# A change to a kernel

A Trainium2 kernel in raw Bass. Each change is traced through the code before it is run; then its result is given, and at the end why.

## The inputs

From the reference program:

~~~python
kernel_name = 'mk_decoder_postln_d1_seqx_r8_c9b5de'
~~~

The reference program's inputs, by name, type and shape:

~~~text
x: float32 [2, 512, 128]
ctx_1024: float32 [2, 32, 128]
L0_attn_Wq: float32 [128, 128]
L0_attn_bq: float32 [128]
L0_attn_Wk: float32 [128, 128]
L0_attn_bk: float32 [128]
L0_attn_Wv: float32 [128, 128]
L0_attn_bv: float32 [128]
L0_attn_Wo: float32 [128, 128]
L0_attn_bo: float32 [128]
L0_attn_rel_key: float32 [256, 8]
L0_xattn_ln_g: float32 [128]
L0_xattn_ln_b: float32 [128]
L0_xattn_Wq: float32 [128, 1024]
L0_xattn_Wkv: float32 [128, 2048]
L0_xattn_Wm: float32 [128, 1024]
L0_xattn_Wo: float32 [1024, 128]
L0_xattn_bo: float32 [128]
L0_ffn_wg: float32 [128, 8]
L0_ffn_W: float32 [8, 128, 128]
L0_ffn_b: float32 [8, 128]
~~~

## The kernel

This version passes the check below. Parts that the changes do not touch are left out, as marked.

~~~python
from contextlib import ExitStack
import concourse.bass as bass
from concourse import mybir
from concourse.alu_op_type import AluOpType as ALU
F32 = mybir.dt.float32
F32R = mybir.dt.float32r
BF16 = mybir.dt.bfloat16
ACT = mybir.ActivationFunctionType
AX = mybir.AxisListType
P = 128
NB, S, E = 2, 512, 128
T = S // P
EPS = 1e-5
NEG = -1e30
H, HD, REL = 16, 8, 256
QI = P // H
GI = 32
GT = GI // QI
G = S // GI
WIN = S - QI
TW = WIN + GI
SCALE_A = HD ** -0.5
def chunks(g):
    return -(-GI * (g + 1) // P)
TR0 = [sum(chunks(k) for k in range(g)) for g in range(G + 1)]
NTR = TR0[G]
assert NTR % 4 == 0
XD, M = 64, 32
NP = 8
KEYS = S + M
KH = KEYS // 2
NU = NP * T
SCALE_B = XD ** -0.5
NE, CAP = 8, NB * S // 8
EXPERT_BANKS = (0, 2, 6)
TT = NB * T
PREP_1 = (1, 3, 5, 7)
SETUP = (9, 11, 13)
WO_0, LN_0, APPLY_0, LN_1, APPLY_1, XN_0 = 17, 18, 20, 21, 23, 24
PIECES_0 = (25, 26, 27, 28)
LNS = ((0, "attention"), (0, "inner"), (1, "attention"), (1, "inner"), (0, "memories"), (1, "memories"))
LN_MORE = 2 * T + 1
LN_BEGIN, LN = 2 * T + 1, 3 * T + 1
N_LOADS_A, N_LOADS_B = 5, 9
OWN = (slice(0, XD), slice(XD, 2 * XD))
OTHER = OWN[::-1]
TOKENS = (slice(0, S), slice(M, KEYS))
MEMORIES = (slice(S, KEYS), slice(0, M))
MEM, Q, K, V = range(4)
A_PJ, V_PJ, G_PJ = 7, 10, 2
A_Q, A_K = 3, 6
V_MEM = 6
def decoder_layer(nc, x, ctx, wq, bq, wk, bk, wv, bv, wo, bo, rel, ln_g, ln_b, xwq, xwkv, xwm, xwo, xbo,
                  wg, we, be, out):
    with ExitStack() as stack:
        def sb(name, shape, dt=F32):
            return stack.enter_context(nc.sbuf_tensor(name, shape, dt))
        def sem(name):
            return stack.enter_context(nc.semaphore(name))
        ident = sb("ident", [P, P])
        ones_row = sb("ones_row", [1, P])
        ones_bf = sb("ones_bf", [P, P], BF16)
        before = sb("before", [P, P], BF16)
        head_mask = sb("head_mask", [P, H])
        quad_mask = sb("quad_mask", [P, 4])
        power = sb("power", [P, TT])
        rank = sb("rank", [P, NE])
        wqkv = sb("wqkv", [P, 3, E])
        wo_sb = sb("wo_sb", [P, E])
        bcols = sb("bcols", [P, 5])
        rows = sb("rows", [1, 3, E])
        rel_sb = sb("rel_sb", [P, REL // P, HD])
        rel_ext = sb("rel_ext", [HD, TW + QI])
        toep = sb("toep", [P, TW])
        xwo_sb = sb("xwo_sb", [P, NP, E])
        ctx_sb = sb("ctx_sb", [NB * M, E])
        ctxT = sb("ctxT", [P, NB * M])
        wg_sb = sb("wg_sb", [P, NE])
        we_sb = sb("we_sb", [P, NE, E])
        weT = sb("weT", [P, NE, E])
        be_sb = sb("be_sb", [NE, E])
        x_sb = [sb(f"x_sb{b}", [P, T, E]) for b in range(NB)]
        xT = sb("xT", [P, S])
        qT = [sb(f"qT{b}", [P, S]) for b in range(NB)]
        kT = [sb(f"kT{b}", [P, S]) for b in range(NB)]
        v_sb = [sb(f"v_sb{b}", [P, T, E]) for b in range(NB)]
        q_rep = sb("q_rep", [NB * QI * HD, H, S])
        q_heads = [sb(f"q_heads{k}", [P, GI, H]) for k in range(2)]
        q_pos = [sb(f"q_pos{k}", [P, GI, H]) for k in range(2)]
        prob_a = [sb(f"prob_a{k}", [P, GT, S]) for k in range(2)]
# ... lines 91 to 101 left out
        x2 = sb("x2", [P, TT, E])
# ... lines 103 to 115 left out
        x2T = sb("x2T", [P, TT * P])
        lg = sb("lg", [P, TT, NE])
        ex = sb("ex", [P, TT, NE])
        cand = sb("cand", [P, TT, NE])
        chosen = sb("chosen", [P, TT, NE])
        chosen_bf = sb("chosen_bf", [P, TT, NE], BF16)
        coef = sb("coef", [P, TT, NE])
        tok = sb("tok", [P, 5, TT])
        coefT = sb("coefT", [NE, TT * P])
        parts = [probT_a[:, k, :].rearrange("p (e n) -> p e n", n=E) for k in range(3)]
        y_out = sb("y_out", [P, TT, E])
        q_scratch = nc.dram_tensor("q_scratch", (NB, P, S), F32, kind="Internal").ap()
        bank = stack.enter_context(nc.psum_tensor("bank", [P, 8, 512], F32))
        ld_x, ld_q, ld_rel, ld_a, ld_b = [sem("ld_x0"), sem("ld_x1")], sem("ld_q"), sem("ld_rel"), sem("ld_a"), sem("ld_b")
        ld_pair = [sem("ld_pair0"), sem("ld_pair1")]
        sc_w, sc_r = sem("scratch_written"), sem("q_rep_loaded")
        g_const, v_set, pe_set, a_set = sem("g_const"), sem("v_set"), sem("pe_set"), sem("a_set")
        ld_toep = sem("toeplitz_loaded")
        pe_prep, v_prep, a_prep = sem("pe_prep"), sem("v_prep"), sem("a_prep")
        g_build = sem("g_build")
        pe_sa, v_maxa, a_expa, v_rca, v_na = sem("pe_scores_a"), sem("v_max_a"), sem("a_exp_a"), sem("v_recip_a"), sem("v_norm_a")
        pe_tra, v_eva, a_eva, pe_pva, v_oa = sem("pe_transposed_a"), sem("v_evac_a"), sem("a_evac_a"), sem("pe_pv_a"), sem("v_out_a")
        pe_wo, v_za, v_zb, v_ln, g_pow = sem("pe_wo"), sem("v_resid_a"), sem("v_resid_b"), sem("v_ln"), sem("g_pow")
        pe_xn, a_xn = sem("pe_xn"), sem("a_xn")
        pe_pj, a_pj, v_pj, g_pj = sem("pe_proj"), sem("a_proj"), sem("v_proj"), sem("g_proj")
        pe_sb, v_maxb, a_expb, v_rcb, v_nb, g_nb = sem("pe_scores_b"), sem("v_max_b"), sem("a_exp_b"), sem("v_recip_b"), sem("v_norm_b"), sem("g_norm_b")
        pe_trb, v_evb, v_evm, a_evb, pe_pvb, a_ob = sem("pe_transposed_b"), sem("v_evac_b"), sem("v_evac_mem"), sem("a_evac_b"), sem("pe_pv_b"), sem("a_out_b")
        pe_wob = sem("pe_wo_b")
        pe_m, v_m, a_m = sem("pe_moe"), sem("v_moe"), sem("a_moe")
# ... lines 145 to 150 left out
        def stand_alone(eng, name):
            eng.sem_inc(passed[name])
        block = stack.enter_context(nc.Block())
        @block.sync
        def _(sp):
            sp.dma_start(x_sb[0][:], x_rows[0]).then_inc(ld_x[0], 16)
            sp.dma_start(wqkv[:, 0, :], wq).then_inc(ld_q, 16)
            sp.dma_start(bcols[:, 0:1], bq.rearrange("(p a) -> p a", a=1)).then_inc(ld_q, 16)
            sp.dma_start(wqkv[:, 1, :], wk).then_inc(ld_a, 16)
            sp.dma_start(wqkv[:, 2, :], wv).then_inc(ld_a, 16)
            sp.dma_start(bcols[:, 1:2], bk.rearrange("(p a) -> p a", a=1)).then_inc(ld_a, 16)
            sp.dma_start(rows[:, 0, :], bv.rearrange("(a n) -> a n", a=1)).then_inc(ld_a, 16)
            sp.dma_start(rows[:, 1, :], bo.rearrange("(a n) -> a n", a=1)).then_inc(ld_a, 16)
            for b in range(NB):
                sp.wait_ge(a_prep, b + 1)
                sp.dma_start(q_scratch[b], qT[b][:]).then_inc(sc_w, 16)
                sp.wait_ge(sc_w, 16 * (b + 1))
                for i in range(b * QI, (b + 1) * QI):
                    sp.dma_start(q_rep[HD * i:HD * (i + 1), :, :],
                                 q_scratch[b].rearrange("(h d) i -> d h i", d=HD)).then_inc(sc_r, 16)
                if b == 0:
                    sp.dma_start(x_sb[1][:], x_rows[1]).then_inc(ld_x[1], 16)
                    sp.dma_start(wo_sb[:], wo).then_inc(ld_b, 16)
                    sp.dma_start(xwo_sb[:], xwo.rearrange("(c p) n -> p c n", p=P)).then_inc(ld_b, 16)
                    sp.dma_start(rows[:, 2, :], xbo.rearrange("(a n) -> a n", a=1)).then_inc(ld_b, 16)
                    sp.dma_start(bcols[:, 2:3], ln_g.rearrange("(p a) -> p a", a=1)).then_inc(ld_b, 16)
                    sp.dma_start(bcols[:, 3:4], ln_b.rearrange("(p a) -> p a", a=1)).then_inc(ld_b, 16)
                    sp.dma_start(ctx_sb[:], ctx.rearrange("b m e -> (b m) e")).then_inc(ld_b, 16)
                    sp.dma_start(wg_sb[:], wg).then_inc(ld_b, 16)
                    sp.dma_start(we_sb[:], we.rearrange("e f h -> f e h")).then_inc(ld_b, 16)
                    sp.dma_start(be_sb[:], be).then_inc(ld_b, 16)
            def load_pair(p, k):
                for j, src in enumerate((xwq[:, bass.ds(p * P, P)], xwkv[:, bass.ds(p * P, P)],
                                         xwkv[:, bass.ds(p * P + NP * P, P)], xwm[:, bass.ds(p * P, P)])):
                    sp.dma_start(w_pair[k][:, j, :], src).then_inc(ld_pair[k], 16)
            load_pair(0, 0)
            load_pair(1, 1)
            for b in range(NB):
                with sp.Fori(1 - b, NP // 2) as r:
                    for k in range(2):
                        sp.wait_ge(pe_pj, r * 8 + (b * 4 * NP + 4 * (k - 1)))
                        load_pair(r * 2 + k, k)
            for n in range(NB):
                sp.wait_ge(v_lnm, LN_MORE * (n + 1))
                sp.dma_start(out_rows[:, T * n:T * (n + 1), :], y_out[:, T * n:T * (n + 1), :]).then_inc(st_out, 16)
            sp.wait_ge(st_out, 16 * NB)
        @block.gpsimd
        def _(pool):
            def masked(out, base, mult, pattern, op, fill, n):
                pool.wait_ge(g_const, n)
                pool.affine_select(out=out, in_=out, compare_op=op, fill=fill, base=base, pattern=pattern,
                                   channel_multiplier=mult).then_inc(g_const, 1)
            pool.memset(ident[:], 0.0).then_inc(g_const, 1)
            masked(ident[:], 0, 1, [[-1, P]], ALU.not_equal, 1.0, 1)
            pool.memset(head_mask[:], 1.0).then_inc(g_const, 1)
            masked(head_mask[:], 0, 1, [[-HD, H]], ALU.is_ge, 0.0, 3)
            masked(head_mask[:], HD - 1, -1, [[HD, H]], ALU.is_ge, 0.0, 4)
            pool.memset(toep[:], 0.0).then_inc(g_const, 1)
            masked(toep[:], WIN - QI * HD, 1, [[-1, TW]], ALU.is_ge, NEG, 6)
            for k in range(2):
                pool.memset(q_pos[k][:], 0.0).then_inc(g_const, 1)
            pool.memset(ones_row[:], 1.0).then_inc(g_const, 1)
            for k in range(2):
                masked(q_pos[k][:].rearrange("p (t i) h -> p t i h", i=QI), -QI * HD, 1,
                       [[0, GT], [-1, QI], [0, H]], ALU.not_equal, 1.0, 9)
            pool.memset(power[:], -0.5).then_inc(g_const, 1)
            pool.memset(ones_bf[:], 1.0).then_inc(g_const, 1)
            pool.memset(before[:], 1.0).then_inc(g_const, 1)
            masked(before[:], -1, -1, [[1, P]], ALU.is_ge, 0.0, 15)
            pool.iota(rank[:], [[-1, NE]], base=NE, channel_multiplier=0, allow_small_or_imprecise_dtypes=True).then_inc(g_const, 1)
            def build(gg):
                k, b, g = gg % 2, gg // G, gg % G
                if g == 0:
                    pool.wait_ge(a_prep, b + 1)
                if gg >= 2:
                    pool.wait_ge(pe_sa, GT * (gg - 1))
                cols = qT[b][:, GI * g:GI * (g + 1)].unsqueeze(2).broadcast_to([P, GI, H])
                pool.tensor_tensor(q_heads[k][:], cols, head_mask[:].unsqueeze(1).broadcast_to([P, GI, H]),
                                   ALU.mult).then_inc(g_build, 1)
                if g == 0:
                    pool.wait_ge(sc_r, 16 * QI * (b + 1))
                if b > 0:
                    pool.wait_ge(g_build, 2 * gg + 1)
                n = QI * HD
                part = slice(n * b, n * (b + 1))
                rep = q_rep[part, :, GI * g:GI * (g + 1)].rearrange("p h (t i) -> p t i h", i=QI)
                pick = head_mask[part, QI * b:QI * (b + 1)].unsqueeze(1).unsqueeze(3).broadcast_to([n, GT, QI, H])
                pool.tensor_tensor(q_pos[k][0:n].rearrange("p (t i) h -> p t i h", i=QI), rep, pick,
                                   ALU.mult).then_inc(g_build, 1)
                if b > 0:
                    pool.wait_ge(g_build, 2 * gg + 2)
            def rsqrt(n):
                pool.wait_ge(v_ln, LN * n + LN_BEGIN)
                pool.tensor_tensor(rstd[:, 0:T], var_eps[:, 0:T], power[:, 0:T], ALU.pow).then_inc(g_pow, 1)
                pool.wait_ge(g_pow, n + 1)
            def normalise(u, i):
                pool.wait_ge(v_rcb, u * 2 + 1)
                stand_alone(pool, "pool")
                row = prob_b[i][:, 0, :]
                pool.tensor_scalar(row, row, stat_b[:, 2, 0:1], 1.0, ALU.mult,
                                   ALU.mult).then_inc(g_nb, 1)
# ... lines 252 to 257 left out
            def split_q(pg, k):
                pool.wait_ge(a_pj, pg * A_PJ + A_Q)
                for h in range(2):
                    if h == 1:
                        pool.wait_ge(g_pj, pg * G_PJ + 1)
                    stand_alone(pool, "pool")
                    pool.tensor_tensor(q_low[k][OWN[h], h, :], q_raw[OWN[h], :], q_high[k][OWN[h], h, :].bitcast(F32),
                                       ALU.subtract).then_inc(g_pj, 1)
                pool.wait_ge(g_pj, pg * G_PJ + 2)
            def unit(pg, k, it, slot=None):
                u = pg * 4 + it
                if slot != NB * NU - 1:
                    normalise(u + 1, 1 - it % 2)
                if it == 1 and (slot is None or slot < NB * NU - T):
                    pool.wait_ge(g_nb, u + 2)
                    split_q(pg + 1, 1 - k)
                if slot in (0, 1):
                    rsqrt(2 + slot)
                if slot == NU:
                    rsqrt(4)
# ... lines 278 to 289 left out
            for t in range(TT):
                part = parts[t % 3]
                pool.wait_ge(a_part, 4 * (t + 1))
                pool.tensor_tensor(part[:, 0:2, :], part[:, 0:2, :], part[:, 2:4, :], ALU.add).then_inc(g_sum, 1)
                pool.wait_ge(g_sum, 2 * t + 1)
                pool.tensor_tensor(part[:, 0, :], part[:, 0, :], part[:, 1, :], ALU.add).then_inc(g_sum, 1)
                if t == 5 or t == TT - 1:
                    b = int(t == TT - 1)
                    pool.wait_ge(v_lnm, LN_MORE * b + T + 1)
                    pool.tensor_tensor(rstd[:, T * b:T * (b + 1)], var_eps[:, T * b:T * (b + 1)],
                                       power[:, 0:T], ALU.pow).then_inc(g_powf, 1)
        @block.scalar
        def _(act):
            def copy(out, in_, done):
                act.activation(out, in_, ACT.Copy).then_inc(done, 1)
            act.dma_start(rel_sb[:], rel.rearrange("(c p) d -> p c d", p=P)).then_inc(ld_rel, 16)
            act.wait_ge(pe_set, 1)
            r_cols = bank[0:HD, 0, 0:REL]
            copy(rel_ext[:, REL:2 * REL], r_cols, a_set)
            act.activation(rel_ext[:, 0:REL], r_cols[:, 0:1].broadcast_to([HD, REL]), ACT.Copy).then_inc(a_set, 1)
            rest = TW + QI - 2 * REL
            act.activation(rel_ext[:, 2 * REL:], r_cols[:, REL - 1:REL].broadcast_to([HD, rest]), ACT.Copy).then_inc(a_set, 1)
            def prep_q(b, n):
                act.wait_ge(pe_prep, 4 * b + 2)
                act.activation(qT[b][:], bank[:, n, :], ACT.Identity, bias=bcols[:, 4:5],
                               scale=SCALE_A).then_inc(a_prep, 1)
            def xn_evac(b):
                act.wait_ge(pe_xn, b + 1)
                act.activation(xnT[b][:], bank[:, 7, :], ACT.Identity, bias=bcols[:, 3:4],
                               scale=bcols[:, 2:3]).then_inc(a_xn, 1)
            def exp_a(gg, t):
                act.wait_ge(v_maxa, GT * gg + t + 1)
                n = GI * (gg % G + 1)
                act.activation(prob_a[gg % 2][:, t, 0:n], bank[:, t, 0:n], ACT.Exp,
                               bias=stat_a[:, 0, gg % 2, t:t + 1], scale=1.0,
                               accum_out=stat_a[:, 1, gg % 2, t:t + 1]).then_inc(a_expa, 1)
            def piece(pg, k, j):
                act.wait_ge(pe_pj, pg * 4 + (j + 1))
                if j == Q:
                    act.activation(q_raw[:], bank[:, 7, :], ACT.Copy, scale=SCALE_B).then_inc(a_pj, 1)
                    for h in range(2):
                        act.activation(q_high[k][OWN[h], h, :], bank[OWN[h], 7, :], ACT.Copy,
                                       scale=SCALE_B).then_inc(a_pj, 1)
                if j == K:
                    copy(k_raw[:], bank[:, 7, :], a_pj)
                    for h in range(2):
                        copy(k_split[k][OWN[h], h, TOKENS[h]], bank[OWN[h], 7, :], a_pj)
                if j == V:
                    copy(v_pair[k][:], bank[:, 7, :].rearrange("p (t n) -> p t n", n=P), a_pj)
            def exp_b(u, h, i):
                act.wait_ge(v_maxb, u * 2 + (h + 1))
                act.activation(prob_b[i][:, h, :].rearrange("p (c n) -> p c n", c=2), bank[:, 2 * h:2 * h + 2, 0:KH],
                               ACT.Exp, bias=stat_b[:, 0, h:h + 1], scale=1.0,
                               accum_out=stat_b[:, 1, h:h + 1]).then_inc(a_expb, 1)
            act.wait_ge(v_set, 1)
            prep_q(0, 4)
            act.wait_ge(a_set, 3)
            act.wait_ge(g_const, 7)
            for i in range(QI):
                act.dma_start(toep[HD * i:HD * (i + 1), :],
                             rel_ext[:, QI - 1 - i:QI - 1 - i + TW]).then_inc(ld_toep, 16)
            for t in range(GT):
                exp_a(0, t)
            for gg in range(NB * G):
                if gg == PREP_1[1]:
                    prep_q(1, 7)
                if gg in SETUP:
                    n = SETUP.index(gg)
                    act.wait_ge(pe_set, n + 2)
                    if n < 2:
                        copy(weT[:, 4 * n:4 * n + 4, :], bank[:, 7, :].rearrange("p (e f) -> p e f", f=E), a_set)
                    else:
                        copy(ctxT[:], bank[:, 7, 0:NB * M], a_set)
                if gg == XN_0:
                    act.wait_ge(ld_b, 16 * N_LOADS_B)
                    xn_evac(0)
                if gg in PIECES_0[Q:]:
# ... lines 367 to 369 left out
                for t in range(GT):
# ... lines 371 to 375 left out
                    if t < chunks(gg % G) and n % 2 == 1:
                        rows_n = min(P, GI * (gg % G + 1) - P * t)
                        act.wait_ge(pe_tra, n + 1)
                        copy(probT_a[0:rows_n, t, :], bank[0:rows_n, 5, :], a_eva)
            def unit(pg, k, it, slot=None):
                u = pg * 4 + it
                last = slot == NB * NU - 1
                act.wait_ge(pe_trb, u * 2 + 2)
                copy(probT_b[1][:], bank[:, 5, :].rearrange("p (c n) -> p c n", n=P), a_evb)
                if not last:
                    exp_b(u + 1, 0, 1 - it % 2)
                    exp_b(u + 1, 1, 1 - it % 2)
                act.wait_ge(pe_pvb, u + 1)
                p = slot // T % NP if slot is not None else pg - pg_row[0]
                copy(outT_b[:, bass.ds(p, 1), it * P:(it + 1) * P], bank[:, 6, 0:P].unsqueeze(1), a_ob)
                if it != 2 and (slot is None or slot < NB * NU - T):
                    piece(pg + 1, 1 - k, (Q, K, None, V)[it])
                if slot == 3:
                    xn_evac(1)
# ... lines 395 to 398 left out
                    unit(b * NP, 0, it, b * NU + it)
                with act.Fori(0, NP // 2 - 1) as r:
                    for k in (1, 0):
                        for it in range(T):
                            unit(r * 2 + (b * NP + 2 - k), k, it)
                for it in range(T):
                    unit(b * NP + NP - 1, 1, it, b * NU + NU - T + it)
            for b in range(NB):
                act.wait_ge(pe_m, 2 * b + 1)
                copy(x2T[:, b * S:(b + 1) * S], bank[:, b, :], a_m)
            act.wait_ge(v_m, 2)
            act.activation(ex[:], lg[:], ACT.Exp).then_inc(a_m, 1)
            act.wait_ge(v_m, 10)
            def scaled_parts(t):
                act.wait_ge(pe_y, t + 1)
                if t >= 3:
                    act.wait_ge(v_fin, 2 * (t - 3) + 1)
                for e in range(4):
                    act.activation(parts[t % 3][:, e, :], bank[:, EXPERT_BANKS[t % 3] + 1, e * E:(e + 1) * E], ACT.Copy,
                                   scale=coef[:, t, 4 + e:5 + e]).then_inc(a_part, 1)
            scaled_parts(0)
            act.wait_ge(pe_m, 6)
            for b in range(NB):
                copy(coefT[:, b * S:(b + 1) * S], bank[0:NE, 4 + b, :], a_m)
# ... lines 423 to 425 left out
        def _(pe):
            def transpose_to(out, in_, k=P):
                return pe.transpose(out, in_, ident[0:k, 0:k])
            def add_bias(n, row):
                return pe.matmul(bank[:, n, :], ones_row[:], rows[:, row, :].unsqueeze(1).broadcast_to([1, T, E]),
                                 start=False, stop=True, skip_group_check=True)
            pe.wait_ge(ld_rel, 16)
            pe.wait_ge(g_const, 2)
            for c in range(REL // P):
                last = transpose_to(bank[0:HD, 0, c * P:(c + 1) * P], rel_sb[:, c, :])
            last.then_inc(pe_set, 1)
            def setup(n):
                if n == 0:
                    pe.wait_ge(ld_b, 16 * N_LOADS_B)
                    pe.wait_ge(v_prep, 6)
                else:
                    pe.wait_ge(a_set, n + 3)
                if n < 2:
                    for e in range(4):
                        last = transpose_to(bank[:, 7, e * E:(e + 1) * E], we_sb[:, 4 * n + e, :])
                else:
                    last = transpose_to(bank[:, 7, 0:NB * M], ctx_sb[:], NB * M)
                last.then_inc(pe_set, 1)
            def prep_x(b):
                pe.wait_ge(ld_x[b], 16)
                for t in range(T):
                    last = transpose_to(bank[:, 7, t * P:(t + 1) * P], x_sb[b][:, t, :])
                last.then_inc(pe_prep, 1)
            def prep(b, j, n):
                if j < 2:
                    pe.matmul(bank[:, n, :], wqkv[:, j, :], xT[:], start=True, stop=True).then_inc(pe_prep, 1)
                else:
                    for t in range(T):
                        pe.matmul(bank[:, n, t * E:(t + 1) * E], xT[:, t * P:(t + 1) * P], wqkv[:, 2, :],
                                  start=(t == 0), stop=False, skip_group_check=True)
                    add_bias(n, 0).then_inc(pe_prep, 1)
            def scores_a(gg, t):
                b, g = gg // G, gg % G
                if t == 0:
                    pe.wait_ge(g_build, 2 * (gg + 1))
                if g == 0 and t == 0:
                    pe.wait_ge(v_prep, b * 3 + 2)
                if gg == 0 and t == 0:
                    pe.wait_ge(ld_toep, 16 * QI)
                if gg > 0:
                    pe.wait_ge(a_expa, GT * (gg - 1) + t + 1)
                n = GI * (g + 1)
                first = WIN - (GI * g + QI * t)
                tile = slice(QI * t, QI * (t + 1))
                pe.matmul(bank[:, t, 0:n], q_heads[gg % 2][:, tile, :], kT[b][:, 0:n], start=True, stop=False)
                pe.matmul(bank[:, t, 0:n], q_pos[gg % 2][:, tile, :], toep[:, first:first + n],
                          start=False, stop=True).then_inc(pe_sa, 1)
            def evacuated(n):
                pe.wait_ge((v_eva, a_eva)[n % 2], n // 2 + 1)
            def transposes_a(gg, c):
                g = gg % G
                n = gg // G * NTR + TR0[g] + c
                if c == 0:
                    pe.wait_ge(v_na, GT * (gg + 1))
                if gg == 0 and c == 0:
                    pe.wait_ge(a_prep, 1)
                    pe.wait_ge(v_prep, 3)
                if n >= 2:
                    evacuated(n - 2)
# ... lines 490 to 494 left out
            def pv_a(gg, c):
# ... lines 496 to 499 left out
                if gg == G and c == 0:
                    pe.wait_ge(v_prep, 6)
                rows_n = min(P, GI * (g + 1) - P * c)
                for q in range(4):
# ... lines 504 to 509 left out
            def wo_a(b):
                pe.wait_ge(v_oa, 2 * G * (b + 1))
                for t in range(T):
                    pe.matmul(bank[:, 7, t * E:(t + 1) * E], outT_a[b][:, t * P:(t + 1) * P], wo_sb[:],
                              start=(t == 0), stop=False, skip_group_check=True)
                add_bias(7, 1).then_inc(pe_wo, 1)
            def xn_transposes(b):
                pe.wait_ge(v_ln, LN * (2 * b + 2))
                for t in range(T):
                    last = transpose_to(bank[:, 7, t * P:(t + 1) * P], x1n[:, t, :])
                last.then_inc(pe_xn, 1)
            def piece(pg, k, row, j, n=7, tiles=range(T)):
                first = isinstance(pg, int) and pg == 0
                if j == MEM:
# ... lines 524 to 526 left out
                    pe.matmul(bank[0:M, n, 3 * P:4 * P], memories, w_pair[k][:, 3, :], start=True,
                              stop=True).then_inc(pe_pj, 1)
                if j == Q:
                    if not first:
                        pe.wait_ge(a_pj, pg * A_PJ)
                    pe.matmul(bank[:, n, :], w_pair[k][:, 0, :], xnT[row][:], start=True, stop=True).then_inc(pe_pj, 1)
                if j == K:
                    pe.wait_ge(a_pj, pg * A_PJ + A_Q)
                    pe.matmul(bank[:, n, :], w_pair[k][:, 1, :], xnT[row][:], start=True, stop=True).then_inc(pe_pj, 1)
                if j == V:
                    if tiles[0] == 0:
# ... lines 538 to 541 left out
                    if tiles[-1] == T - 1:
                        last.then_inc(pe_pj, 1)
            def scores_b(pg, k, it, h, u=None):
                if h == 0 and u is not None:
                    pe.wait_ge(a_expb, u * 2 + 1)
                if it == 0 and h == 0:
                    pe.wait_ge(v_pj, pg * V_PJ + V_PJ)
                    pe.wait_ge(g_pj, pg * G_PJ + G_PJ)
                for c in range(2):
                    for q in (q_high, q_low):
                        last = pe.matmul(bank[:, 2 * h + c, 0:KH], q[k][:, h, it * P:(it + 1) * P],
                                         k_split[k][:, h, c * KH:(c + 1) * KH], start=(q is q_high), stop=(q is q_low))
                last.then_inc(pe_sb, 1)
            prep_x(0)
            pe.wait_ge(v_prep, 1)
            pe.wait_ge(ld_q, 2 * 16)
            prep(0, 0, 4)
            pe.wait_ge(ld_a, 16 * N_LOADS_A)
            prep(0, 1, 5)
            pe.wait_ge(g_const, 10)
            prep(0, 2, 6)
            pe.wait_ge(a_set, 3)
            for t in range(GT):
                scores_a(0, t)
            for gg in range(NB * G):
                if gg == PREP_1[0]:
                    prep_x(1)
                if gg == PREP_1[1]:
                    pe.wait_ge(v_prep, 4)
                    prep(1, 0, 7)
                if gg == PREP_1[2]:
                    pe.wait_ge(a_prep, 2)
                    prep(1, 1, 7)
                if gg == PREP_1[3]:
                    pe.wait_ge(v_prep, 5)
                    prep(1, 2, 7)
                if gg in SETUP:
                    setup(SETUP.index(gg))
                if gg == WO_0:
                    pe.wait_ge(a_set, 6)
                    wo_a(0)
                if gg == XN_0:
                    xn_transposes(0)
                if gg in PIECES_0:
                    if gg == PIECES_0[0]:
                        pe.wait_ge(a_xn, 1)
                    if gg == PIECES_0[Q]:
                        pe.wait_ge(v_pj, V_MEM)
                    piece(0, 0, 0, PIECES_0.index(gg))
# ... lines 591 to 594 left out
                if gg == NB * G - 1:
                    pe.wait_ge(v_set, 8)
                    pe.wait_ge(a_expa, NB * G * GT)
                for t in range(GT):
# ... lines 599 to 607 left out
            def wo_b(pairs, tiles):
                for p in pairs:
                    for t in tiles:
                        pe.matmul(bank[:, 7, t * E:(t + 1) * E], outT_b[:, p, t * P:(t + 1) * P],
                                  xwo_sb[:, p, :], start=(p == 0 and t == 0), stop=False, skip_group_check=True)
            def unit(pg, k, row, it, slot=None):
                u = pg * 4 + it
                def next_scores(h):
                    if it < T - 1:
                        scores_b(pg, k, it + 1, h, u)
                    elif slot != NB * NU - 1:
                        scores_b(pg + 1, 1 - k, 0, h, u)
# ... lines 620 to 677 left out
                with pe.Fori(0, NP // 2 - 1) as r:
                    for k in (1, 0):
                        for it in range(T):
                            unit(r * 2 + (b * NP + 2 - k), k, b, it)
                for it in range(T):
                    unit(b * NP + NP - 1, 1, b, it, b * NU + NU - T + it)
            pe.wait_ge(a_ob, NB * NU)
            wo_b((NP - 1, ), range(T))
            add_bias(7, 2).then_inc(pe_wob, 1)
            for b in range(NB):
                pe.wait_ge(v_ln, (len(LNS) - 1 + b) * LN)
                for t in range(T):
                    last = transpose_to(bank[:, b, t * P:(t + 1) * P], x2[:, b * T + t, :])
                last.then_inc(pe_m, 1)
                pe.wait_ge(a_m, b + 1)
                for t in range(b * T, (b + 1) * T):
                    last = pe.matmul(bank[:, 4, t * NE:(t + 1) * NE], x2T[:, t * P:(t + 1) * P], wg_sb[:],
                                     start=True, stop=True)
                last.then_inc(pe_m, 1)
            def experts(t):
                if t >= 3:
                    pe.wait_ge(v_acc, 4 * (t - 2))
                    pe.wait_ge(a_part, 4 * (t - 2))
                for c in range(2):
                    last = pe.matmul(bank[:, EXPERT_BANKS[t % 3] + c, :], x2T[:, t * P:(t + 1) * P],
                                     weT[:, 4 * c:4 * c + 4, :].rearrange("p e f -> p (e f)"), start=True, stop=True)
                last.then_inc(pe_y, 1)
            experts(0)
            pe.wait_ge(v_m, 8)
            pe.wait_ge(g_const, 17)
            for t in range(TT - 1):
                pe.matmul(bank[:, 5, (t + 1) * NE:TT * NE], ones_bf[:],
                          chosen_bf[:, t:t + 1, :].broadcast_to([P, TT - 1 - t, NE]),
                          start=(t == 0), stop=False, skip_group_check=True)
            pe.matmul(bank[:, 5, 0:TT * NE], before[:], chosen_bf[:].rearrange("p t e -> p (t e)"),
                      start=False, stop=True, skip_group_check=True).then_inc(pe_m, 1)
            experts(1)
            pe.wait_ge(v_zb, NB)
            experts(2)
            pe.wait_ge(v_m, 10)
            for t in range(TT):
                last = transpose_to(bank[0:NE, 4 + t // 4, (t % 4) * P:(t % 4 + 1) * P], coef[:, t, :])
            last.then_inc(pe_m, 1)
            pe.wait_ge(a_m, 5)
            for t in range(TT):
                last = pe.matmul(bank[:, 4 + t // 4, (t % 4) * P:(t % 4 + 1) * P], coefT[:, t * P:(t + 1) * P],
                                 be_sb[:], start=True, stop=True)
            last.then_inc(pe_m, 1)
            for t in range(3, TT):
                experts(t)
        @block.vector
        def _(dve):
            dve.wait_ge(ld_q, 2 * 16)
            dve.tensor_scalar(bcols[:, 4:5], bcols[:, 0:1], SCALE_A, None, ALU.mult).then_inc(v_set, 1)
            dve.wait_ge(g_const, 5)
            dve.tensor_reduce(quad_mask[:], head_mask[:].rearrange("p (c q) -> p q c", q=4), AX.X,
                              ALU.add).then_inc(v_set, 1)
            def prep_x(b):
                dve.wait_ge(pe_prep, b * 4 + 1)
                dve.tensor_copy(xT[:], bank[:, 7, :]).then_inc(v_prep, 1)
            def prep_k(b, n):
                dve.wait_ge(pe_prep, b * 4 + 3)
                dve.tensor_scalar(kT[b][:], bank[:, n, :], bcols[:, 1:2], None, ALU.add).then_inc(v_prep, 1)
            def prep_v(b, n):
                dve.wait_ge(pe_prep, b * 4 + 4)
                dve.tensor_copy(v_sb[b][:], bank[:, n, :].rearrange("p (t e) -> p t e", e=E)).then_inc(v_prep, 1)
            def max_a(gg, t):
                dve.wait_ge(pe_sa, GT * gg + t + 1)
                dve.tensor_reduce(stat_a[:, 0, gg % 2, t:t + 1], bank[:, t, 0:GI * (gg % G + 1)], AX.X, ALU.max,
                                  negate=True).then_inc(v_maxa, 1)
            def normalise_a(gg, t):
                dve.wait_ge(a_expa, GT * gg + t + 1)
                dve.reciprocal(stat_a[:, 2, gg % 2, t:t + 1], stat_a[:, 1, gg % 2, t:t + 1]).then_inc(v_rca, 1)
                dve.wait_ge(v_rca, GT * gg + t + 1)
                row = prob_a[gg % 2][:, t, 0:GI * (gg % G + 1)]
                dve.tensor_scalar(row, row, stat_a[:, 2, gg % 2, t:t + 1], None, ALU.mult).then_inc(v_na, 1)
            def ln_begin(i, src):
                v0 = LN * i
                for t in range(T):
                    dve.bn_stats(stats[:, t, :], src[:, t, :]).then_inc(v_ln, 1)
                for t in range(T):
                    dve.wait_ge(v_ln, v0 + t + 1)
                    dve.bn_aggr(moments[:, t, :], stats[:, t, :]).then_inc(v_ln, 1)
                dve.wait_ge(v_ln, v0 + 2 * T)
                dve.tensor_scalar(var_eps[:, 0:T], moments[:, 0:T, 1], EPS, None, ALU.add).then_inc(v_ln, 1)
            def ln_apply(i, src, out):
                dve.wait_ge(g_pow, i + 1)
                for t in range(T):
                    dve.tensor_scalar(out[:, t, :], src[:, t, :], moments[:, t, 0:1], rstd[:, t:t + 1],
                                      ALU.subtract, ALU.mult).then_inc(v_ln, 1)
                dve.wait_ge(v_ln, LN * (i + 1))
            def row_tiles(tile, b):
                return tile[:, b * T:(b + 1) * T, :]
            def residual_a(b):
                dve.wait_ge(pe_wo, b + 1)
                dve.tensor_tensor(row_tiles(z, b), bank[:, 7, :].rearrange("p (t e) -> p t e", e=E), x_sb[b][:],
                                  ALU.add).then_inc(v_za, 1)
                dve.wait_ge(v_za, b + 1)
            def residual_b(b):
                dve.wait_ge(pe_wob, b + 1)
                dve.tensor_tensor(row_tiles(z, b), bank[:, 7, :].rearrange("p (t e) -> p t e", e=E), x1[b][:],
                                  ALU.add).then_inc(v_zb, 1)
                dve.wait_ge(v_zb, b + 1)
            def piece(pg, k, j, n=7):
# ... lines 782 to 802 left out
            def max_b(u, h):
                dve.wait_ge(pe_sb, u * 2 + (h + 1))
                dve.tensor_reduce(stat_b[:, 0, h:h + 1], bank[:, 2 * h:2 * h + 2, 0:KH], AX.XY, ALU.max,
                                  negate=True).then_inc(v_maxb, 1)
            def recip_b(u, h, i):
                dve.wait_ge(a_expb, u * 2 + (h + 1))
                dve.reciprocal(stat_b[:, 2, h:h + 1], stat_b[:, 1, h:h + 1]).then_inc(v_rcb, 1)
                if h == 1:
                    dve.wait_ge(v_rcb, u * 2 + 2)
                    stand_alone(dve, "dve")
                    dve.tensor_scalar(prob_b[i][:, 1, :], prob_b[i][:, 1, :], stat_b[:, 2, 1:2], None, ALU.mult).then_inc(v_nb, 1)
            def take_out(gg):
                b, g = gg // G, gg % G
                dve.wait_ge(pe_pva, gg + 1)
                dve.tensor_tensor(o_masked[:], bank[:, 6, 0:P].rearrange("p (i q) -> p i q", q=4),
                                  quad_mask[:].unsqueeze(1).broadcast_to([P, GI, 4]), ALU.mult).then_inc(v_oa, 1)
                dve.wait_ge(v_oa, 2 * gg + 1)
                dve.tensor_reduce(outT_a[b][:, GI * g:GI * (g + 1)], o_masked[:], AX.X, ALU.add).then_inc(v_oa, 1)
# ... lines 821 to 874 left out
            def unit(pg, k, it, slot=None):
                u = pg * 4 + it
                last = slot == NB * NU - 1
                projects = slot is None or slot < NB * NU - T
                if not last:
                    max_b(u + 1, 0)
                dve.wait_ge(pe_trb, u * 2 + 1)
                dve.tensor_copy(probT_b[0][:], bank[:, 4, :].rearrange("p (c n) -> p c n", n=P)).then_inc(v_evb, 1)
                if slot == 0:
                    residual_a(1)
                if slot == NU:
                    residual_b(0)
                dve.wait_ge(pe_trb, u * 2 + 2)
                dve.tensor_copy(probTm[:], bank[0:2 * M, 6, P:2 * P]).then_inc(v_evm, 1)
                if projects and it == 0:
                    piece(pg + 1, 1 - k, MEM, 6)
                if not last:
                    max_b(u + 1, 1)
                if projects and it == 2:
                    piece(pg + 1, 1 - k, K)
                if not last:
                    recip_b(u + 1, 0, 1 - it % 2)
                    recip_b(u + 1, 1, 1 - it % 2)
                if projects and it == 1:
                    piece(pg + 1, 1 - k, Q)
                if slot == 0:
                    ln_begin(2, row_tiles(z, 1))
                if slot == 1:
                    ln_apply(2, row_tiles(z, 1), x1[1])
                    ln_begin(3, x1[1])
                if slot == 2:
                    ln_apply(3, x1[1], x1n)
                if slot == NU:
                    ln_begin(4, row_tiles(z, 0))
                if slot == NU + 2:
                    ln_apply(4, row_tiles(z, 0), row_tiles(x2, 0))
# ... lines 911 to 922 left out
            def step(ins, n):
                ins.then_inc(v_m, 1)
                dve.wait_ge(v_m, n)
            def over_experts(col):
                return tok[:, col, :].unsqueeze(2).broadcast_to([P, TT, NE])
# ... lines 928 to 950 left out
            def accumulate(t, e):
                if e == 0:
                    dve.wait_ge(pe_y, t + 1)
                else:
                    dve.wait_ge(v_acc, 4 * t + e)
                y = bank[:, EXPERT_BANKS[t % 3], e * E:(e + 1) * E]
                dve.scalar_tensor_tensor(out=z[:, t, :], in0=y, scalar=coef[:, t, e:e + 1],
                                         in1=(z if e else x2)[:, t, :], op0=ALU.mult,
                                         op1=ALU.add).then_inc(v_acc, 1)
# ... lines 960 to 972 left out
            def last_ln_begin(b):
                for t in range(b * T, (b + 1) * T):
                    dve.wait_ge(v_lnf, t + 1)
                    dve.bn_aggr(moments[:, t, :], stats[:, t, :]).then_inc(v_lnm, 1)
                dve.wait_ge(v_lnm, LN_MORE * b + T)
                dve.tensor_scalar(var_eps[:, b * T:(b + 1) * T], moments[:, b * T:(b + 1) * T, 1], EPS, None,
                                  ALU.add).then_inc(v_lnm, 1)
            def last_ln_apply(b):
                dve.wait_ge(g_powf, b + 1)
                for t in range(b * T, (b + 1) * T):
                    dve.tensor_scalar(y_out[:, t, :], z[:, t, :], moments[:, t, 0:1], rstd[:, t:t + 1],
                                      ALU.subtract, ALU.mult).then_inc(v_lnm, 1)
# ... lines 985 to 996 left out
_INS = ['x', 'ctx_1024', 'L0_attn_Wq', 'L0_attn_bq', 'L0_attn_Wk', 'L0_attn_bk', 'L0_attn_Wv', 'L0_attn_bv',
        'L0_attn_Wo', 'L0_attn_bo', 'L0_attn_rel_key', 'L0_xattn_ln_g', 'L0_xattn_ln_b', 'L0_xattn_Wq',
        'L0_xattn_Wkv', 'L0_xattn_Wm', 'L0_xattn_Wo', 'L0_xattn_bo', 'L0_ffn_wg', 'L0_ffn_W', 'L0_ffn_b']
def kernel(**inputs):
# ... lines 1001 to 1005 left out
    for name in _INS:
        a = np.ascontiguousarray(inputs[name])
        arrays[f"in_{name}"] = a
        args.append(nc.dram_tensor(f"in_{name}", a.shape, mybir.dt.from_np(a.dtype), kind="ExternalInput").ap())
    out = nc.dram_tensor("out_x", (NB, S, E), F32, kind="ExternalOutput").ap()
# ... lines 1011 to 1013 left out
~~~

## The check

Each version is built for the chip and then run in the instruction-level simulator with its race detector on. The run must end, and the outputs must be finite and agree with the reference within bounds. A version can fail by a data race, a semaphore race, a deadlock, NaN or inf, wrong values, a read of memory that it has not written, or a refusal by the build. The simulator fills memory that was never written with NaN and refuses most reads of bytes that still belong to an earlier tile. The race detector takes semaphore waits and drains, with what follows from them, as order. Queue order serves between TensorE's matmuls and transposes, except in the row-tile case below; on another engine it does not order a compute instruction's write after an earlier compute instruction's read, whatever the distance. It also counts as data races, when nothing orders them, two engines on one PSUM bank and 32-partition quadrant, reads included; two matmuls from different row tiles of one tiling mode into one bank and quadrant; and two Pool instructions in which different Q7 cores both read or both write the same 16 partitions, the cores being counted from each operand's start partition. A wait on an engine's compute instruction covers its earlier compute instructions. Most reads of SBUF or PSUM bytes last written under another tensor's name are refused, padding included.

## Change 1, to the kernel above

~~~diff
--- before.py
+++ after.py
@@ -32,7 +32,8 @@
 NU = NP * T
 SCALE_B = XD ** -0.5
 NE, CAP = 8, NB * S // 8
-EXPERT_BANKS = (0, 2, 6)
+EXPERT_BANKS = (2, 0, 6)
+X2T_BANKS = (0, 5)
 TT = NB * T
 PREP_1 = (1, 3, 5, 7)
 SETUP = (9, 11, 13)
@@ -41,12 +42,13 @@
 LNS = ((0, "attention"), (0, "inner"), (1, "attention"), (1, "inner"), (0, "memories"), (1, "memories"))
 LN_MORE = 2 * T + 1
 LN_BEGIN, LN = 2 * T + 1, 3 * T + 1
-N_LOADS_A, N_LOADS_B = 5, 9
+N_LOADS_A, N_LOADS_B = 6, 9
 OWN = (slice(0, XD), slice(XD, 2 * XD))
 OTHER = OWN[::-1]
 TOKENS = (slice(0, S), slice(M, KEYS))
 MEMORIES = (slice(S, KEYS), slice(0, M))
 MEM, Q, K, V = range(4)
+Q_REP_PARTS = ((slice(0, P), slice(P, S)), (slice(0, S), ))
 A_PJ, V_PJ, G_PJ = 7, 10, 2
 A_Q, A_K = 3, 6
 V_MEM = 6
@@ -67,10 +69,11 @@
         rank = sb("rank", [P, NE])
         wqkv = sb("wqkv", [P, 3, E])
         wo_sb = sb("wo_sb", [P, E])
-        bcols = sb("bcols", [P, 5])
+        bcols = sb("bcols", [P, 7])
         rows = sb("rows", [1, 3, E])
         rel_sb = sb("rel_sb", [P, REL // P, HD])
         rel_ext = sb("rel_ext", [HD, TW + QI])
+        minus_rel0 = sb("minus_rel0", [HD, 1])
         toep = sb("toep", [P, TW])
         xwo_sb = sb("xwo_sb", [P, NP, E])
         ctx_sb = sb("ctx_sb", [NB * M, E])
@@ -129,7 +132,7 @@
         ld_x, ld_q, ld_rel, ld_a, ld_b = [sem("ld_x0"), sem("ld_x1")], sem("ld_q"), sem("ld_rel"), sem("ld_a"), sem("ld_b")
         ld_pair = [sem("ld_pair0"), sem("ld_pair1")]
         sc_w, sc_r = sem("scratch_written"), sem("q_rep_loaded")
-        g_const, v_set, pe_set, a_set = sem("g_const"), sem("v_set"), sem("pe_set"), sem("a_set")
+        g_const, v_set, v_bias, pe_set, a_set = sem("g_const"), sem("v_set"), sem("v_bias"), sem("pe_set"), sem("a_set")
         ld_toep = sem("toeplitz_loaded")
         pe_prep, v_prep, a_prep = sem("pe_prep"), sem("v_prep"), sem("a_prep")
         g_build = sem("g_build")
@@ -159,15 +162,20 @@
             sp.dma_start(wqkv[:, 1, :], wk).then_inc(ld_a, 16)
             sp.dma_start(wqkv[:, 2, :], wv).then_inc(ld_a, 16)
             sp.dma_start(bcols[:, 1:2], bk.rearrange("(p a) -> p a", a=1)).then_inc(ld_a, 16)
+            sp.dma_start(bcols[:, 5:6].rearrange("(h d) a -> h (d a)", d=HD),
+                         rel[0:1, :].broadcast_to([H, HD])).then_inc(ld_a, 16)
             sp.dma_start(rows[:, 0, :], bv.rearrange("(a n) -> a n", a=1)).then_inc(ld_a, 16)
             sp.dma_start(rows[:, 1, :], bo.rearrange("(a n) -> a n", a=1)).then_inc(ld_a, 16)
             for b in range(NB):
                 sp.wait_ge(a_prep, b + 1)
-                sp.dma_start(q_scratch[b], qT[b][:]).then_inc(sc_w, 16)
-                sp.wait_ge(sc_w, 16 * (b + 1))
-                for i in range(b * QI, (b + 1) * QI):
-                    sp.dma_start(q_rep[HD * i:HD * (i + 1), :, :],
-                                 q_scratch[b].rearrange("(h d) i -> d h i", d=HD)).then_inc(sc_r, 16)
+                parts_of_row = Q_REP_PARTS[b]
+                for part in parts_of_row:
+                    sp.dma_start(q_scratch[b, :, part], qT[b][:, part]).then_inc(sc_w, 16)
+                for n, part in enumerate(parts_of_row):
+                    sp.wait_ge(sc_w, 16 * (len(parts_of_row) if n or b else 1) + 16 * len(Q_REP_PARTS[0]) * b)
+                    for i in range(b * QI, (b + 1) * QI):
+                        sp.dma_start(q_rep[HD * i:HD * (i + 1), :, part],
+                                     q_scratch[b, :, part].rearrange("(h d) i -> d h i", d=HD)).then_inc(sc_r, 16)
                 if b == 0:
                     sp.dma_start(x_sb[1][:], x_rows[1]).then_inc(ld_x[1], 16)
                     sp.dma_start(wo_sb[:], wo).then_inc(ld_b, 16)
@@ -227,8 +235,8 @@
                 cols = qT[b][:, GI * g:GI * (g + 1)].unsqueeze(2).broadcast_to([P, GI, H])
                 pool.tensor_tensor(q_heads[k][:], cols, head_mask[:].unsqueeze(1).broadcast_to([P, GI, H]),
                                    ALU.mult).then_inc(g_build, 1)
-                if g == 0:
-                    pool.wait_ge(sc_r, 16 * QI * (b + 1))
+                if gg in (0, P // GI, G):
+                    pool.wait_ge(sc_r, 16 * QI * (1 + (0, P // GI, G).index(gg)))
                 if b > 0:
                     pool.wait_ge(g_build, 2 * gg + 1)
                 n = QI * HD
@@ -305,10 +313,14 @@
             act.dma_start(rel_sb[:], rel.rearrange("(c p) d -> p c d", p=P)).then_inc(ld_rel, 16)
             act.wait_ge(pe_set, 1)
             r_cols = bank[0:HD, 0, 0:REL]
-            copy(rel_ext[:, REL:2 * REL], r_cols, a_set)
-            act.activation(rel_ext[:, 0:REL], r_cols[:, 0:1].broadcast_to([HD, REL]), ACT.Copy).then_inc(a_set, 1)
+            act.activation(minus_rel0[:], r_cols[:, 0:1], ACT.Copy, scale=-1.0).then_inc(a_set, 1)
+            act.wait_ge(a_set, 1)
+            def less_rel0(out, in_):
+                act.activation(out, in_, ACT.Identity, bias=minus_rel0[:], scale=1.0).then_inc(a_set, 1)
+            less_rel0(rel_ext[:, REL:2 * REL], r_cols)
+            less_rel0(rel_ext[:, 0:REL], r_cols[:, 0:1].broadcast_to([HD, REL]))
             rest = TW + QI - 2 * REL
-            act.activation(rel_ext[:, 2 * REL:], r_cols[:, REL - 1:REL].broadcast_to([HD, rest]), ACT.Copy).then_inc(a_set, 1)
+            less_rel0(rel_ext[:, 2 * REL:], r_cols[:, REL - 1:REL].broadcast_to([HD, rest]))
             def prep_q(b, n):
                 act.wait_ge(pe_prep, 4 * b + 2)
                 act.activation(qT[b][:], bank[:, n, :], ACT.Identity, bias=bcols[:, 4:5],
@@ -343,7 +355,7 @@
                                accum_out=stat_b[:, 1, h:h + 1]).then_inc(a_expb, 1)
             act.wait_ge(v_set, 1)
             prep_q(0, 4)
-            act.wait_ge(a_set, 3)
+            act.wait_ge(a_set, 4)
             act.wait_ge(g_const, 7)
             for i in range(QI):
                 act.dma_start(toep[HD * i:HD * (i + 1), :],
@@ -405,7 +417,7 @@
                     unit(b * NP + NP - 1, 1, it, b * NU + NU - T + it)
             for b in range(NB):
                 act.wait_ge(pe_m, 2 * b + 1)
-                copy(x2T[:, b * S:(b + 1) * S], bank[:, b, :], a_m)
+                copy(x2T[:, b * S:(b + 1) * S], bank[:, X2T_BANKS[b], :], a_m)
             act.wait_ge(v_m, 2)
             act.activation(ex[:], lg[:], ACT.Exp).then_inc(a_m, 1)
             act.wait_ge(v_m, 10)
@@ -439,7 +451,7 @@
                     pe.wait_ge(ld_b, 16 * N_LOADS_B)
                     pe.wait_ge(v_prep, 6)
                 else:
-                    pe.wait_ge(a_set, n + 3)
+                    pe.wait_ge(a_set, n + 4)
                 if n < 2:
                     for e in range(4):
                         last = transpose_to(bank[:, 7, e * E:(e + 1) * E], we_sb[:, 4 * n + e, :])
@@ -470,10 +482,13 @@
                 if gg > 0:
                     pe.wait_ge(a_expa, GT * (gg - 1) + t + 1)
                 n = GI * (g + 1)
-                first = WIN - (GI * g + QI * t)
+                q0 = GI * g + QI * t
                 tile = slice(QI * t, QI * (t + 1))
-                pe.matmul(bank[:, t, 0:n], q_heads[gg % 2][:, tile, :], kT[b][:, 0:n], start=True, stop=False)
-                pe.matmul(bank[:, t, 0:n], q_pos[gg % 2][:, tile, :], toep[:, first:first + n],
+                near = max(0, q0 - REL)
+                if near:
+                    pe.matmul(bank[:, t, 0:near], q_heads[gg % 2][:, tile, :], kT[b][:, 0:near], start=True, stop=True)
+                pe.matmul(bank[:, t, near:n], q_heads[gg % 2][:, tile, :], kT[b][:, near:n], start=True, stop=False)
+                pe.matmul(bank[:, t, near:n], q_pos[gg % 2][:, tile, :], toep[:, WIN - q0 + near:WIN - q0 + n],
                           start=False, stop=True).then_inc(pe_sa, 1)
             def evacuated(n):
                 pe.wait_ge((v_eva, a_eva)[n % 2], n // 2 + 1)
@@ -560,7 +575,7 @@
             prep(0, 1, 5)
             pe.wait_ge(g_const, 10)
             prep(0, 2, 6)
-            pe.wait_ge(a_set, 3)
+            pe.wait_ge(a_set, 4)
             for t in range(GT):
                 scores_a(0, t)
             for gg in range(NB * G):
@@ -578,7 +593,7 @@
                 if gg in SETUP:
                     setup(SETUP.index(gg))
                 if gg == WO_0:
-                    pe.wait_ge(a_set, 6)
+                    pe.wait_ge(a_set, 7)
                     wo_a(0)
                 if gg == XN_0:
                     xn_transposes(0)
@@ -684,16 +699,6 @@
             pe.wait_ge(a_ob, NB * NU)
             wo_b((NP - 1, ), range(T))
             add_bias(7, 2).then_inc(pe_wob, 1)
-            for b in range(NB):
-                pe.wait_ge(v_ln, (len(LNS) - 1 + b) * LN)
-                for t in range(T):
-                    last = transpose_to(bank[:, b, t * P:(t + 1) * P], x2[:, b * T + t, :])
-                last.then_inc(pe_m, 1)
-                pe.wait_ge(a_m, b + 1)
-                for t in range(b * T, (b + 1) * T):
-                    last = pe.matmul(bank[:, 4, t * NE:(t + 1) * NE], x2T[:, t * P:(t + 1) * P], wg_sb[:],
-                                     start=True, stop=True)
-                last.then_inc(pe_m, 1)
             def experts(t):
                 if t >= 3:
                     pe.wait_ge(v_acc, 4 * (t - 2))
@@ -702,7 +707,17 @@
                     last = pe.matmul(bank[:, EXPERT_BANKS[t % 3] + c, :], x2T[:, t * P:(t + 1) * P],
                                      weT[:, 4 * c:4 * c + 4, :].rearrange("p e f -> p (e f)"), start=True, stop=True)
                 last.then_inc(pe_y, 1)
-            experts(0)
+            for b in range(NB):
+                pe.wait_ge(v_ln, (len(LNS) - 1 + b) * LN)
+                for t in range(T):
+                    last = transpose_to(bank[:, X2T_BANKS[b], t * P:(t + 1) * P], x2[:, b * T + t, :])
+                last.then_inc(pe_m, 1)
+                pe.wait_ge(a_m, b + 1)
+                for t in range(b * T, (b + 1) * T):
+                    last = pe.matmul(bank[:, 4, t * NE:(t + 1) * NE], x2T[:, t * P:(t + 1) * P], wg_sb[:],
+                                     start=True, stop=True)
+                last.then_inc(pe_m, 1)
+                experts(b)
             pe.wait_ge(v_m, 8)
             pe.wait_ge(g_const, 17)
             for t in range(TT - 1):
@@ -711,7 +726,6 @@
                           start=(t == 0), stop=False, skip_group_check=True)
             pe.matmul(bank[:, 5, 0:TT * NE], before[:], chosen_bf[:].rearrange("p t e -> p (t e)"),
                       start=False, stop=True, skip_group_check=True).then_inc(pe_m, 1)
-            experts(1)
             pe.wait_ge(v_zb, NB)
             experts(2)
             pe.wait_ge(v_m, 10)
@@ -737,7 +751,10 @@
                 dve.tensor_copy(xT[:], bank[:, 7, :]).then_inc(v_prep, 1)
             def prep_k(b, n):
                 dve.wait_ge(pe_prep, b * 4 + 3)
-                dve.tensor_scalar(kT[b][:], bank[:, n, :], bcols[:, 1:2], None, ALU.add).then_inc(v_prep, 1)
+                if b == 0:
+                    dve.tensor_tensor(bcols[:, 6:7], bcols[:, 1:2], bcols[:, 5:6], ALU.add).then_inc(v_bias, 1)
+                    dve.wait_ge(v_bias, 1)
+                dve.tensor_scalar(kT[b][:], bank[:, n, :], bcols[:, 6:7], None, ALU.add).then_inc(v_prep, 1)
             def prep_v(b, n):
                 dve.wait_ge(pe_prep, b * 4 + 4)
                 dve.tensor_copy(v_sb[b][:], bank[:, n, :].rearrange("p (t e) -> p t e", e=E)).then_inc(v_prep, 1)
~~~

### Trace

1. The diff in order.
   - `EXPERT_BANKS` becomes (2, 0, 6); `X2T_BANKS` = (0, 5) is new.
   - `N_LOADS_A` 5→6. `Q_REP_PARTS` gives row 0 columns 0:128 and 128:512, and row 1 columns 0:512.
   - `bcols` has 7 columns; `minus_rel0` [8,1] and semaphore `v_bias` are new.
   - SP loads `rel[0:1]` into `bcols[:, 5:6]` on `ld_a`; the scratch store and `q_rep` loads are split, on `sc_w` and `sc_r`.
   - Pool waits on `sc_r` at gg 0, 4, 16.
   - ACT subtracts rel row 0 from `rel_ext`; `a_set` has four early increments; waits are shifted.
   - ACT reads `X2T_BANKS[b]`.
   - PE scores omit the position matmul on far keys.
   - PE tail: `experts(0)` and `experts(1)` move into the row loop.
   - DVE `prep_k` adds column 5 to column 1 into column 6.

2. `a_set` count. `minus_rel0` makes 1, the three `less_rel0` make 4, then weT halves 5 and 6, `ctxT` 7. PE waits 4 before scores, `n + 4` = 5 and 6 in `setup`, 7 at `WO_0`. ACT waits 4 before the toep DMAs, and `act.wait_ge(a_set, 1)` orders the bias read after its write. The counts agree.

3. Does the algebra hold? `toep[HD*i+d, c]` = `rel_ext[d, 7-i+c]`, with c = 504 − q0 + key, so the index is 511 − (q0 + i − key). Indices 0..256 hold rel row 0 minus itself, zero, for distance 255 and more. `near = q0 - 256`: a key below it has distance at least 257, unmasked, so its position term is zero. First trip q0 = 0 gives near 0. A middle trip q0 = 264 gives near 8, n at least 288. Last q0 = 504: near 248, n 512, toep columns 248:512. The missing q·rel0 comes through the key bias, `bcols[:, 6:7]` = bk + rel0 per head. Correct if column 5 holds rel[0, p mod 8].

4. Column 5 and its write: `bcols[:, 5:6].rearrange("(h d) a -> h (d a)", d=HD)`. The destination's first dim steps 8 partitions, 16 times; the second steps one partition, 8 times. The Trainium skill's DMA page says an SBUF-side pattern whose non-leading dim steps whole partitions builds and runs but mis-addresses on the chip: the partition comes from dim 0 only. With a 7-element row, partition 8h would receive elements 5, 12, 19, ..., and partitions such as 1 would keep column 5 unwritten. `prep_k` would then read unwritten bytes. Whether the simulator reproduces this or walks the pattern flat is not shown by the printed code. It remains a real second fault on the chip, uncertain in this check.

5. Ordering of column 5: DVE waits `pe_prep` 3, which PE signals after `ld_a` ≥ 96. Six loads of 16 make exactly 96, and the wait takes the full total. `v_bias` 1 then orders column 6. `kT[1]` reuses it. Closed as to order.

6. Scratch store, row b = 0. The loop `for part in parts_of_row: sp.dma_start(q_scratch[b, :, part], ...).then_inc(sc_w, 16)` issues both stores with no wait between them. Only then comes the n = 0 wait: `len(parts_of_row) if n or b else 1` gives 1, so `sc_w` ≥ 16 + 0. The total in flight is 32. Can that 16 come from anything but the first store? Each store adds +1 per SDMA engine as its share lands. The Trainium skill's DMA page says two DMAs in flight on one semaphore let such a wait pass on the later one's early completions, and completion is not FIFO per issuing engine. Eight increments from each store, or sixteen from the second, meet the wait. SP then reads `q_scratch[0, :, 0:128]` while the first store may be unfinished. Nothing else orders that read: `a_prep` 1 precedes both stores. For n = 1 the wait is 32, a full total. For b = 1 it is 16 + 32 = 48, also full. So only the first wait is ambiguous here, and it is so on every build.

7. Is `sc_r` sound? Row 0 first issues 8 loads (128), then waits only for `sc_w` 32 and issues 8 more, up to 256. Pool at gg = 0 waits 16·8·1 = 128. SP does not wait for `sc_r`, so the second eight may be in flight, and their increments can supply part of the 128 before the first eight have landed. Pool then reads `q_rep[0:64, :, 0:32]` possibly unfilled. At gg = 4 it waits 256, the full total of row 0. At gg = 16 it waits 384, and row 1's loads are gated by `a_prep` 2. Is that gate after Pool's 256 wait? ACT's `prep_q(1, 7)` is at gg = 3 and its `pe_prep` 6 comes from PE at gg 3. Pool's `build(4)` wait on 256 need not precede it, so row 1's eight loads may also be in flight while row 0's second eight are pending. The old code waited 128 in `build(0)`, which scores at gg 0 required, so row 1 could not overlap it. This adds another ambiguous wait.

8. Bank conflicts in the tail. `experts(0)` writes banks 2, 3. PE has waited `a_ob` NB·NU, and ACT issued its last `exp_b` before the matching copy; DVE's maxima precede those exps. Bank 0 for `experts(1)` was read by ACT as x2T of row 0, and PE waited `a_m` 1 then 2. Bank 5 takes row 1's transposes; its last reader, the `probT_b[1]` copy, precedes the last `a_ob` on ACT. The rank matmuls in bank 5 come after `a_m` 2. `experts(2)` in 6, 7 follows `v_zb`. `experts(3)` reuses banks 2, 3 and waits `v_acc` 4 and `a_part` 4, t = 0's readers, matching t % 3. These close.

9. `pe_y` counts stay in order 0, 1, 2. Moving the experts needs `x2T` of row 0: `a_m` b+1 covers it. No cycle: `experts(0)` waits on nothing new.

10. Left-out parts of `unit`, `pv_a` and `transposes_a` do not touch `sc_w` or the printed SP issue order, so step 6 does not depend on them.

11. Ranking. First met and independent of hidden lines is the `sc_w` ≥ 16 wait, which increments from two unordered DMAs can meet, followed by the same form on `sc_r` at 128 and 256. Its consequence is an unordered read as well, but the defect is in the semaphore count. The partition-stepping destination of step 4 is a second candidate, its effect in the simulator being uncertain. The expectation is a report of a semaphore race.

Verdict before the run: it fails with a semaphore race (chance of passing: 9 in 100).

### Result

The version was refused by the build.

~~~text
AssertionError: Cannot rearrange SBTensorHandle or PSumTensorHandle across different partitions
  line 1028, in kernel: decoder_layer(nc, *args, out)
  line 157, in decoder_layer: @block.sync
  line 165, in _: sp.dma_start(bcols[:, 5:6].rearrange("(h d) a -> h (d a)", d=HD),
~~~

## Trying a fix

Step 4 found it: the message's line 165 is the `bcols[:, 5:6]` rearrange with `d=HD`, refused for crossing partitions. Sixteen eight-partition loads replace it, so `N_LOADS_A` becomes 21. Steps 6 and 7 found `sc_w` 16 and `sc_r` 128 ambiguous; both are mended, keeping the split.

~~~diff
--- before.py
+++ after.py
@@ -43,5 +43,5 @@
 LN_MORE = 2 * T + 1
 LN_BEGIN, LN = 2 * T + 1, 3 * T + 1
-N_LOADS_A, N_LOADS_B = 6, 9
+N_LOADS_A, N_LOADS_B = 5 + H, 9
 OWN = (slice(0, XD), slice(XD, 2 * XD))
 OTHER = OWN[::-1]
@@ -132,5 +132,5 @@
         ld_x, ld_q, ld_rel, ld_a, ld_b = [sem("ld_x0"), sem("ld_x1")], sem("ld_q"), sem("ld_rel"), sem("ld_a"), sem("ld_b")
         ld_pair = [sem("ld_pair0"), sem("ld_pair1")]
-        sc_w, sc_r = sem("scratch_written"), sem("q_rep_loaded")
+        sc_w, sc_r = sem("scratch_written"), [sem(f"q_rep_loaded{k}") for k in range(3)]
         g_const, v_set, v_bias, pe_set, a_set = sem("g_const"), sem("v_set"), sem("v_bias"), sem("pe_set"), sem("a_set")
         ld_toep = sem("toeplitz_loaded")
@@ -163,6 +163,7 @@
             sp.dma_start(wqkv[:, 2, :], wv).then_inc(ld_a, 16)
             sp.dma_start(bcols[:, 1:2], bk.rearrange("(p a) -> p a", a=1)).then_inc(ld_a, 16)
-            sp.dma_start(bcols[:, 5:6].rearrange("(h d) a -> h (d a)", d=HD),
-                         rel[0:1, :].broadcast_to([H, HD])).then_inc(ld_a, 16)
+            for h in range(H):
+                sp.dma_start(bcols[HD * h:HD * (h + 1), 5:6],
+                             rel[0:1, :].rearrange("a d -> d a")).then_inc(ld_a, 16)
             sp.dma_start(rows[:, 0, :], bv.rearrange("(a n) -> a n", a=1)).then_inc(ld_a, 16)
             sp.dma_start(rows[:, 1, :], bo.rearrange("(a n) -> a n", a=1)).then_inc(ld_a, 16)
@@ -170,11 +171,10 @@
                 sp.wait_ge(a_prep, b + 1)
                 parts_of_row = Q_REP_PARTS[b]
-                for part in parts_of_row:
+                for n, part in enumerate(parts_of_row):
                     sp.dma_start(q_scratch[b, :, part], qT[b][:, part]).then_inc(sc_w, 16)
-                for n, part in enumerate(parts_of_row):
-                    sp.wait_ge(sc_w, 16 * (len(parts_of_row) if n or b else 1) + 16 * len(Q_REP_PARTS[0]) * b)
+                    sp.wait_ge(sc_w, 16 * (n + 1 + len(Q_REP_PARTS[0]) * b))
                     for i in range(b * QI, (b + 1) * QI):
                         sp.dma_start(q_rep[HD * i:HD * (i + 1), :, part],
-                                     q_scratch[b, :, part].rearrange("(h d) i -> d h i", d=HD)).then_inc(sc_r, 16)
+                                     q_scratch[b, :, part].rearrange("(h d) i -> d h i", d=HD)).then_inc(sc_r[2 * b + n], 16)
                 if b == 0:
                     sp.dma_start(x_sb[1][:], x_rows[1]).then_inc(ld_x[1], 16)
@@ -237,5 +237,5 @@
                                    ALU.mult).then_inc(g_build, 1)
                 if gg in (0, P // GI, G):
-                    pool.wait_ge(sc_r, 16 * QI * (1 + (0, P // GI, G).index(gg)))
+                    pool.wait_ge(sc_r[(0, P // GI, G).index(gg)], 16 * QI)
                 if b > 0:
                     pool.wait_ge(g_build, 2 * gg + 1)
~~~

Each load now names eight partitions through dim 0, and 21 loads reach the awaited 336. Stores are waited at 16, 32 and 48 before any later store starts; three `sc_r` semaphores each count one group's full 128. Two more semaphores are needed. Remaining risks are a left-out use of `sc_r`, a build rule for the transposed row source, and the tail's bank reuse beside left-out readers. The traced counts favour passing. Chance of passing: 80 in 100.

The patched version passed the check.

The check passes: the build accepts the sixteen loads, and the simulated run ends with right values under the recounted `ld_a` total. The patched version was not run on a chip. This cures the refused view. No run showed a race on `sc_w` or `sc_r`, so those edits are not proven singly. The one-semaphore `sc_w` order gives up keeping row 0's two stores in flight together; a semaphore per store, in the same lines, would keep that.

## Why change 1 failed

The rule comes from the builder: as the message puts it, an SBTensorHandle or PSumTensorHandle may not be rearranged across different partitions, and here the partition dim is split and merged into a later dim. The Trainium skill's DMA page gives the related principle, that an SBUF-side DMA takes its partitions from dim 0 alone. Before the change `bcols` was filled only through plain partition-by-column slices, and the key bias was `bcols[:, 1:2]`, so nothing there needed such a view.

The trace in hindsight. Step 4 quoted the guilty operand and saw that its second dim steps partitions. It then took from the DMA page that such a pattern builds and runs, left only the simulator's reading open, and made it the second candidate. The printed kernel hinted at the limit: its other printed rearranges of on-chip tensors keep the partitions as dim 0, and head-by-dim splits such as `q_scratch[b].rearrange("(h d) i -> d h i", d=HD)` are on DRAM. The conclusion that it remains "a real second fault on the chip" was false, since no program is built from it.

Step 11 put the `sc_w` wait first, although a build refusal comes before any run. The faults of steps 6 and 7 follow from the printed counts and the page on semaphores shared by DMAs in flight, but no run shows them. In the patched version a later store is issued only after the wait that counts the earlier ones, and each group of eight `q_rep` loads has its own semaphore with its full total awaited. That closes the 16 of step 6 and both the 128 and the 256 of step 7.

To carry over. When a change adds an SBUF-side DMA view, check that no rearrange splits the partition dim into a later dim, and rank a doubtful view as a build question ahead of any race. A short value repeated down the partitions can be loaded by one DMA per partition slice, with the awaited total recounted.
